# A change to a kernel

A Trainium2 kernel in raw Bass. Each change is traced through the code before it is run; then its result is given, and at the end why.

## The inputs

From the reference program:

~~~python
kernel_name = 'mk_seq_preln_d1_jaxref_r8_4cb5c0'
_drawn_inputs = setup_inputs
def setup_inputs(seed: int=0):
    np.random.seed(seed)
    _w = jnp.asarray
    def _L0_attn_setup():
        import jax, jax.numpy as jnp
        import numpy as np
        HEADS = 16
        DIM_HEAD = 64
        EPS = 1e-08
        key = jax.random.key(seed)
        ks = jax.random.split(key, 5)
        B, N, D = (2, 256, 128)
        inner = HEADS * DIM_HEAD
        return {'x': jax.random.normal(ks[0], (B, N, D), jnp.float32), 'Wq': jax.random.normal(ks[1], (D, inner), jnp.float32) * D ** (-0.5), 'Wkv': jax.random.normal(ks[2], (D, 2 * inner), jnp.float32) * D ** (-0.5), 'Wo': jax.random.normal(ks[3], (inner, D), jnp.float32) * inner ** (-0.5), 'bo': jax.random.normal(ks[4], (D,), jnp.float32) * 0.02}
    _L0_attn_in = _L0_attn_setup()
    def _L0_ffn_setup():
        import jax, jax.numpy as jnp
        import numpy as np
        E, H, I = (8, 128, 64)
        NG, TKG, TOPK = (4, 2, 4)
        SCALE = 2.5
        def _mlp(x, wg, wu, wd):
            return jax.nn.silu(x @ wg) * (x @ wu) @ wd
        key = jax.random.key(seed)
        ks = jax.random.split(key, 8)
        s = 0.02
        return {'hidden_states': jax.random.normal(ks[0], (32, 32, H), jnp.float32), 'gate_w': jax.random.normal(ks[1], (E, H), jnp.float32) * np.float32(np.sqrt(2.0 / H)), 'correction_bias': jnp.zeros((E,), jnp.float32), 'Wg': jax.random.normal(ks[2], (E, H, I), jnp.float32) * s, 'Wu': jax.random.normal(ks[3], (E, H, I), jnp.float32) * s, 'Wd': jax.random.normal(ks[4], (E, I, H), jnp.float32) * s, 'Wg_s': jax.random.normal(ks[5], (H, I), jnp.float32) * s, 'Wu_s': jax.random.normal(ks[6], (H, I), jnp.float32) * s, 'Wd_s': jax.random.normal(ks[7], (I, H), jnp.float32) * s}
    _L0_ffn_in = _L0_ffn_setup()
    _d = {'L0_attn_x': _L0_attn_in['x'], 'L0_attn_Wq': _L0_attn_in['Wq'], 'L0_attn_Wkv': _L0_attn_in['Wkv'], 'L0_attn_Wo': _L0_attn_in['Wo'], 'L0_attn_bo': _L0_attn_in['bo'], 'L0_ffn_gate_w': _L0_ffn_in['gate_w'], 'L0_ffn_correction_bias': _L0_ffn_in['correction_bias'], 'L0_ffn_Wg': _L0_ffn_in['Wg'], 'L0_ffn_Wu': _L0_ffn_in['Wu'], 'L0_ffn_Wd': _L0_ffn_in['Wd'], 'L0_ffn_Wg_s': _L0_ffn_in['Wg_s'], 'L0_ffn_Wu_s': _L0_ffn_in['Wu_s'], 'L0_ffn_Wd_s': _L0_ffn_in['Wd_s']}
    _x0 = _d['L0_attn_x']
    _d['L0_attn_x'] = jax.random.normal(jax.random.fold_in(jax.random.key(seed), 1), (4, 1024, 128), dtype=_x0.dtype)
    del _x0
    return _d
def setup_inputs(seed=0):
    import zlib
    import numpy as np
    out = dict(_drawn_inputs(seed))
    spreads = {'L0_ffn_correction_bias': (0.0, 0.8)}
    factors = {'L0_attn_bo': 2.799,
     'L0_ffn_gate_w': 8.0,
     'L0_ffn_Wg': 8.0,
     'L0_ffn_Wu': 8.0,
     'L0_ffn_Wd': 8.0,
     'L0_ffn_Wg_s': 8.0,
     'L0_ffn_Wu_s': 8.0,
     'L0_ffn_Wd_s': 8.0}
    for name, (base, spread) in spreads.items():
        noise = np.random.default_rng([zlib.crc32(name.encode()), seed]).standard_normal(out[name].shape)
        drawn = base * np.exp(spread * noise) if base else spread * noise
        out[name] = jnp.asarray(drawn.astype(out[name].dtype))
    for name, factor in factors.items():
        out[name] = (out[name] * factor).astype(out[name].dtype)
    return out
~~~

## The kernel

This version passes the check below. Parts that the changes do not touch are left out, as marked.

~~~python
from contextlib import ExitStack
import concourse.bass as bass
from concourse import mybir
from concourse.alu_op_type import AluOpType as ALU
F32 = mybir.dt.float32
F32R = mybir.dt.float32r
ACT = mybir.ActivationFunctionType
AX = mybir.AxisListType
P = 128
BANK = 512
LN_EPS = 1e-5
DEN_EPS = 1e-8
TOPK_EPS = 1e-20
ROUTED_SCALE = 2.5
TOPK, TOP_GROUPS = 4, 2
STEPS = 16
P_SLOTS = 8
LAG_T = 5
LAG_COPY = 4
LAG_PV = (6, 7)
LAG_DOWN = 2
SHARED = {0: ("project", 0), 1: ("q", 0), 3: ("q", 1), 5: ("k", 0), 7: ("k", 1),
          9: ("project", 1), 11: ("v", 0), 13: ("v", 1)}
HIGH_STEPS = (8, 9, 11)
LOW_STEPS = (10, 11, 12)
FILL = {("q", 0): 0, ("q", 1): 1, ("k", 0): 2, ("k", 1): 3, ("v", 0): 4, ("v", 1): 5}
FILLS = len(FILL)
SPLITS = 4
def groups_before(step):
    return sum(1 if s // 2 < 4 else 2 for s in range(step))
GROUPS = groups_before(STEPS)
def at_least(eng, sem, value):
    if isinstance(value, int) and value <= 0:
        return
    eng.wait_ge(sem, value)
def build(nc, x, Wq, Wkv, Wo, bo, gate_wT, bias, Wg, Wu, Wd, Wg_s, Wu_s, Wd_s, out):
    B, N, D = x.shape
    INNER = Wq.shape[1]
    DH = 64
    HP = INNER // P
    PAIRS = B * HP
    TB = N // P
    TILES = B * TB
    TT = TB // 2
    E, _, I = Wg.shape
    EI = E * I
    KD = EI // P
    NG = 4
    GS = E // NG
    QSCALE = float(DH) ** -0.5
    HALF = N // 2
    GT = HALF // P
# ... lines 53 to 55 left out
    STACK_DMAS = 12
# ... lines 57 to 59 left out
    with ctx:
        def sb(name, shape, dt=F32):
            return ctx.enter_context(nc.sbuf_tensor(name, shape, dt))
        def pb(name, shape):
            return ctx.enter_context(nc.psum_tensor(name, shape, F32))
        def sem(name):
            return ctx.enter_context(nc.semaphore(name))
# ... lines 67 to 75 left out
        stream = sb("stream", [P, TILES, D])
# ... lines 77 to 79 left out
        mean = sb("mean", [P, TILES])
        diff = sb("diff", [P, TILES])
        var = sb("var", [P, TILES])
        m2 = sb("m2", [P, TILES])
        std = sb("std", [P, TILES])
        rstd = sb("rstd", [P, TILES])
# ... lines 86 to 105 left out
        ffn_in = [flat[0][i].rearrange("p (t d) -> p t d", d=D) for i in range(2)]
# ... lines 107 to 143 left out
        var_ready = sem("var_ready")
        std_ready = sem("std_ready")
# ... lines 146 to 167 left out
        added = sem("added")
        f_normed = sem("f_normed")
        f_T = sem("f_T")
# ... lines 171 to 193 left out
        CONST_LOADS = 8
        LOADS = 4
        def half(c):
            return slice(c * HALF, (c + 1) * HALF)
        def tile_cols(t):
            return slice(t * P, (t + 1) * P)
        def all_pairs(eng, pair):
            pair(0, 0, True, False, True)
            with eng.Fori(0, (PAIRS - 4) // 2) as i:
                pair(i * 2 + 1, 1, True, True, True)
                pair(i * 2 + 2, 0, True, True, True)
            pair(PAIRS - 3, 1, True, True, True)
            pair(PAIRS - 2, 0, True, True, True)
            pair(PAIRS - 1, 1, True, True, False)
            pair(PAIRS, 0, False, True, False)
        def all_groups(eng, group):
            groups = TILES // GT
            group(-1, 1, False, False, True)
            group(0, 0, True, False, True)
            group(1, 1, True, True, True)
            with eng.Fori(0, (groups - 4) // 2) as i:
                group(i * 2 + 2, 0, True, True, True)
                group(i * 2 + 3, 1, True, True, True)
            group(groups - 2, 0, True, True, True)
            group(groups - 1, 1, True, True, False)
            group(groups, 0, False, True, False)
        def before(g, j, cur, prev):
            if j >= LAG_DOWN:
                return (g, j - LAG_DOWN) if cur else None
            return (g - 1, j - LAG_DOWN + GT) if prev else None
        def parts(parity, i):
            if i < 2:
                return xcur[parity][:, half(i)], x_high[:, half(i)], x_low[:, half(i)]
            return wcur[parity][:, 0:2, :], wqk_high[:], wqk_low[:]
        def splits_after(n, cur):
            return cur and (not isinstance(n, int) or n + 2 < PAIRS)
        def lagging(n, s, lag, cur, prev):
            u = s - lag
            if u >= 0:
                return (n, u, 0) if cur else None
            return (n - 1, u + STEPS, 1) if prev else None
        @block.sync
        def _(sp):
            def load_w(parity, c, done):
                sp.dma_start(wcur[parity][:, 0, :], Wq[:, bass.ds(c, P)]).then_inc(done, 16)
                sp.dma_start(wcur[parity][:, 1, :], Wkv[:, bass.ds(c, P)]).then_inc(done, 16)
                sp.dma_start(wcur[parity][:, 2, :],
                             Wkv[:, INNER:2 * INNER][:, bass.ds(c, P)]).then_inc(done, 16)
            for b in range(B):
                sp.dma_start(stream[:, b * TB:(b + 1) * TB, :],
                             x_t[:, b * TB:(b + 1) * TB, :]).then_inc(x_loaded[b], 16)
                if b == 0:
                    load_w(0, 0, first_w_loaded)
# ... lines 247 to 254 left out
            def load(parity, c, token):
                load_w(parity, c, pair_loaded[parity])
                sp.dma_start(xcur[parity][:], xT[:, bass.ds(token, N)]).then_inc(pair_loaded[parity], 16)
            def place(m):
                if isinstance(m, int):
                    return m % HP * P, m // HP * N
                return (m & (HP - 1)) * P, ((m >> 3) & (B - 1)) * N
            def stack_q(m, parity):
                for rows, part in ((0, q_high), (DH, q_low)):
                    for h in range(2):
                        sp.dma_start(q_stack[parity][rows:rows + DH, h, :].bitcast(F32),
                                     part[h * DH:(h + 1) * DH, :].bitcast(F32)).then_inc(stacked, 16)
            def stack_k(m, parity):
                for stack, part in ((kh_stack, k_high), (kl_stack, k_low)):
                    for rows in (0, DH):
                        for h in range(2):
                            sp.dma_start(stack[parity][rows:rows + DH, h, :].bitcast(F32),
                                         part[h * DH:(h + 1) * DH, :].bitcast(F32)).then_inc(stacked, 16)
            def prepare_q(m, parity):
                at_least(sp, low_ready, m * SPLITS + 2)
                stack_q(m, parity)
            def prepare_k(m, parity):
                at_least(sp, low_ready, m * SPLITS + SPLITS)
                stack_k(m, parity)
# ... lines 279 to 283 left out
            def pair(n, parity, cur, prev, nxt):
                prepare_q(n + 1, 1 - parity)
                if not isinstance(n, int) or n + 2 < PAIRS:
                    load(parity, *place(n + 2))
                prepare_k(n + 1, 1 - parity)
# ... lines 289 to 298 left out
        def _(pool):
# ... lines 300 to 311 left out
            for b in range(B):
                pool.wait_ge(normed_ready, 2 * b + 2)
                nc.gpsimd.tensor_tensor(
                    stream[:, b * TB:(b + 1) * TB, :], stream[:, b * TB:(b + 1) * TB, :],
                    bo_all[:].unsqueeze(1).to_broadcast([P, TB, D]), ALU.add).then_inc(bo_added, 1)
            def low_part(m, parity, i):
                src, high, rest = parts(parity, i)
                pool.wait_ge(parts_high, (m - 1) * 3 + i + 1)
                nc.gpsimd.tensor_tensor(rest, src, high.bitcast(F32), ALU.subtract)\
                    .then_inc(parts_low, 1)
            for i in range(3):
                low_part(1, 1, i)
            def pair(n, parity, cur, prev, nxt):
                if not cur:
                    return
                for s in range(STEPS):
                    t, pr = s // 2, probs[s % P_SLOTS]
                    pool.wait_ge(rden_ready, n * STEPS + s + 1)
                    ins = nc.gpsimd.tensor_tensor(pr[:, 0:P], pr[:, 0:P],
                                                  rden[:, s:s + 1].to_broadcast([P, P]), ALU.mult)
                    if t > 0:
                        ins = nc.gpsimd.tensor_scalar(pr[:, P:(t + 1) * P], pr[:, P:(t + 1) * P],
                                                      rden[:, s:s + 1], 1.0, ALU.mult, ALU.mult)
                    ins.then_inc(scaled, 1)
                    if s in LOW_STEPS and splits_after(n, cur):
                        low_part(n + 2, parity, LOW_STEPS.index(s))
            all_pairs(pool, pair)
            def weigh(g, par, j):
                n = g * GT + j
                pool.wait_ge(f_sig, n + 1)
                if j == 0:
                    pool.wait_ge(f_weight, g + 1)
                sg = sig[j % 2][:, 0:EI].rearrange("p (e i) -> p e i", e=E)
                nc.gpsimd.tensor_tensor(sg, sg, weight[par][:, j, :].unsqueeze(2).to_broadcast([P, E, I]),
                                        ALU.mult).then_inc(f_sigw, 1)
            def low_T(g, par):
                pool.wait_ge(f_T_taken, g + 1)
                nc.gpsimd.tensor_tensor(ffn_T_low[par], ffn_T[par], ffn_T_high[par].bitcast(F32),
                                        ALU.subtract).then_inc(f_T_low, 1)
            def group(g, par, cur, prev, nxt):
                if not cur and nxt:
                    low_T(g + 1, 1 - par)
                for j in range(GT):
                    if cur:
                        weigh(g, par, j)
                    if cur and nxt and j == 1:
                        low_T(g + 1, 1 - par)
            all_groups(pool, group)
        @block.scalar
        def _(sc):
            def take_xT(b):
                for c in range(2):
                    sc.wait_ge(normed_T, b * 2 + c + 1)
                    nc.scalar.copy(xT[:, bass.ds(b * N + c * HALF, HALF)], t_ps[c][:]).then_inc(xT_ready, 1)
            def take(m, parity, what, c, bank=m_ps[:]):
                i = FILL[what, c]
                sc.wait_ge(filled, m * FILLS + i + 1)
                if what == "v":
                    if c == 0:
                        at_least(sc, pv_done, (m - 1) * TT)
                    nc.scalar.copy(v[parity][:, c * 4:(c + 1) * 4, :],
                                   bank.rearrange("p (t d) -> p t d", t=4)).then_inc(act_took, 1)
                    return
                if (what, c) == ("q", 0):
                    at_least(sc, stacked, m * STACK_DMAS * 16)
                high = q_high if what == "q" else k_high
                nc.scalar.activation(high[:, half(c)], bank, ACT.Copy,
                                     scale=QSCALE if what == "q" else 1.0).then_inc(act_took, 1)
            def high_part(m, parity, i):
                if i == 0:
                    sc.wait_ge(pair_loaded[parity], ((m + 1) >> 1) * LOADS * 16)
                    at_least(sc, filled, (m - 1) * FILLS + FILL["k", 1] + 1)
                src, high, _ = parts(parity, i)
                nc.scalar.copy(high, src).then_inc(parts_high, 1)
            sc.wait_ge(var_ready, 1)
            nc.scalar.activation(std[:, 0:TB], var[:, 0:TB], ACT.Sqrt).then_inc(std_ready, 1)
            take_xT(0)
            sc.wait_ge(var_ready, 2)
            nc.scalar.activation(std[:, TB:TILES], var[:, TB:TILES], ACT.Sqrt).then_inc(std_ready, 1)
            for what, c in FILL:
                take(0, 0, what, c, first_bank[what, c])
# ... lines 393 to 396 left out
            def exps(n, s):
                t, slot = s // 2, s % P_SLOTS
                if s >= P_SLOTS:
                    at_least(sc, t_ready, n * GROUPS + groups_before(s - P_SLOTS + 1))
                else:
                    at_least(sc, t_ready, (n - 1) * GROUPS + groups_before(s - P_SLOTS + 1 + STEPS))
                sc.wait_ge(max_ready, n * STEPS + s + 1)
                src, dst = s_ps[s % 2], probs[slot]
                if t > 0:
                    nc.scalar.activation(dst[:, 0:t * P], src[:, 0:t * P], ACT.Exp,
                                         bias=neg_max[:, s:s + 1], accum_out=den_left[:, s:s + 1])
                nc.scalar.activation(dst[:, tile_cols(t)], src[:, tile_cols(t)], ACT.Exp,
                                     bias=neg_max[:, s:s + 1]).then_inc(exp_done, 1)
            def take_T(n, u):
                t, two = u // 2, u // 4
                buf = probsT[two % 2][u % 2]
                at_least(sc, pv_done, n * TT + two - 1)
                for j0 in range(0, t + 1, 4):
                    k = min(4, t + 1 - j0)
                    g = groups_before(u) + j0 // 4
                    sc.wait_ge(t_ready, n * GROUPS + g + 1)
                    nc.scalar.copy(buf[:, j0:j0 + k, tile_cols(t % 2)],
                                   t_ps[g % 2][:, 0:k * P].rearrange("p (j q) -> p j q", q=P))\
                        .then_inc(t_taken, 1)
            def pair(n, parity, cur, prev, nxt):
                for s in range(STEPS):
                    if cur:
                        exps(n, s)
                    late = lagging(n, s, LAG_COPY, cur, prev)
                    if late:
                        take_T(late[0], late[1])
                    if s in HIGH_STEPS and splits_after(n, cur):
                        high_part(n + 2, parity, HIGH_STEPS.index(s))
                    if cur and not nxt and s == 8:
                        sc.wait_ge(w_wide_loaded, 2 * 16)
                        sc.wait_ge(stacked, PAIRS * STACK_DMAS * 16)
                        nc.scalar.copy(w_high[:], w_wide).then_inc(w_high_ready, 1)
                    if s in SHARED and nxt and SHARED[s][0] != "project":
                        take(n + 1, 1 - parity, *SHARED[s])
            all_pairs(sc, pair)
            sc.wait_ge(var_ready, 3)
            nc.scalar.activation(std[:], var[:], ACT.Sqrt).then_inc(std_ready, 1)
            def route_copy(g, par):
                sc.wait_ge(f_T, g + 1)
                at_least(sc, f_up, (g - 1) * GT)
                nc.scalar.copy(ffn_T[par], t_ps[0][:])
                nc.scalar.copy(ffn_T_high[par], t_ps[0][:]).then_inc(f_T_taken, 1)
            def route_score(g, par):
                at_least(sc, f_weight, g - 1)
                nc.scalar.activation(scores[par][:].rearrange("p t e -> p (t e)"),
                                     logits_ps, ACT.Sigmoid).then_inc(f_scores, 1)
            def expert(g, j):
                n, k = g * GT + j, j % 2
                sc.wait_ge(f_gates, n + 1)
                at_least(sc, f_silu, n - 1)
                nc.scalar.activation(sig[k][:, 0:EI], s_ps[k][:, 0:EI], ACT.Sigmoid).then_inc(f_sig, 1)
            def expert_shared(g, j):
                n, k = g * GT + j, j % 2
                nc.scalar.activation(sig[k][:, EI:EI + I], sh_ps[k][:, 0:I],
                                     ACT.Sigmoid).then_inc(f_sig_shared, 1)
            def expert_T(g, j):
                n, k = g * GT + j, j % 2
                at_least(sc, f_down, n - 1)
                sc.wait_ge(f_actT, n + 1)
                nc.scalar.copy(actT[k][:, 0:EI], t_ps[0][:])
                nc.scalar.copy(actT[k][0:I, EI:EI + P], sh_ps[k][0:I, 2 * I:2 * I + P])\
                    .then_inc(f_actT_taken, 1)
            def group(g, par, cur, prev, nxt):
                if not cur and nxt:
                    route_copy(g + 1, 1 - par)
                    sc.wait_ge(f_logits, 1)
                    route_score(g + 1, 1 - par)
                for j in range(GT):
                    late = before(g, j, cur, prev)
                    if cur:
                        expert(g, j)
                    if late:
                        expert_T(*late)
                    if cur:
                        sc.wait_ge(f_up, g * GT + j + 1)
                    if cur and nxt and j == 1:
                        route_score(g + 1, 1 - par)
                    if cur:
                        expert_shared(g, j)
                    if cur and nxt and j == 0:
                        route_copy(g + 1, 1 - par)
                    if prev and j == 2:
                        store(g - 1, 1 - par)
            def store(g, par):
                sc.wait_ge(f_result, g * GT + GT)
                sc.dma_start(out_t[:, bass.ds(g * GT, GT), :],
                             result[par].rearrange("p (t d) -> p t d", d=D)).then_inc(stored[par], 16)
            all_groups(sc, group)
            for done in stored:
                sc.wait_ge(done, TILES // GT // 2 * 16)
        @block.vector
        def _(dve):
            links = [0]
            def link(ins):
                links[0] += 1
                ins.then_inc(stat_link, 1)
                dve.wait_ge(stat_link, links[0])
            def spread(first, end):
                some = slice(first, end)
                me, mo = stats[:, some, 1], stats[:, some, 4]
                nc.vector.tensor_tensor(mean2[:, some], me, mo, ALU.add)
                nc.vector.tensor_tensor(diff[:, some], me, mo, ALU.subtract)
                link(nc.vector.tensor_tensor(m2[:, some], stats[:, some, 2], stats[:, some, 5], ALU.add))
                nc.vector.tensor_scalar(mean[:, some], mean2[:, some], 0.5, None, ALU.mult)
                link(nc.vector.scalar_tensor_tensor(var[:, some], diff[:, some], 0.25, diff[:, some],
                                                    ALU.mult, ALU.mult))
                link(nc.vector.scalar_tensor_tensor(var[:, some], m2[:, some], 1.0 / D, var[:, some],
                                                    ALU.mult, ALU.add))
                nc.vector.tensor_scalar(var[:, some], var[:, some], LN_EPS, None, ALU.add)\
                    .then_inc(var_ready, 1)
            def statistics(tiles):
                for t in tiles:
                    last = nc.vector.bn_stats(stats[:, t, :], stream[:, t, :])
                return last
            def normalise(b):
                for c in range(2):
                    if b > 0:
                        dve.wait_ge(normed_T, 2 * b - 1 + c)
                    for t in range(4 * c, 4 * c + 4):
                        tile = b * TB + t
                        last = nc.vector.tensor_scalar(normed[:, t, :], stream[:, tile, :],
                                                       mean[:, tile:tile + 1], rstd[:, tile:tile + 1],
                                                       ALU.subtract, ALU.mult)
                    last.then_inc(normed_ready, 1)
            def low(m, what, c, bank=m_ps[:]):
                dve.wait_ge(act_took, m * FILLS + FILL[what, c] + 1)
                high, rest = (q_high, q_low) if what == "q" else (k_high, k_low)
                nc.vector.scalar_tensor_tensor(
                    rest[:, half(c)], bank, QSCALE if what == "q" else 1.0,
                    high[:, half(c)].bitcast(F32), ALU.mult, ALU.subtract).then_inc(low_ready, 1)
            dve.wait_ge(x_loaded[0], 16)
            link(statistics(range(TB)))
            spread(0, TB)
            dve.wait_ge(std_ready, 1)
            link(nc.vector.reciprocal(rstd[:, 0:TB], std[:, 0:TB]))
            normalise(0)
            for b in range(1, B):
                dve.wait_ge(x_loaded[b], 16)
                last = statistics(range(b * TB, (b + 1) * TB))
            link(last)
            spread(TB, TILES)
            dve.wait_ge(std_ready, 2)
            link(nc.vector.reciprocal(rstd[:, TB:TILES], std[:, TB:TILES]))
            for what, c in FILL:
                if what != "v":
# ... lines 547 to 550 left out
            def row_max(n, s):
                dve.wait_ge(s_ready, n * STEPS + s + 1)
                nc.vector.tensor_reduce(neg_max[:, s:s + 1], s_ps[s % 2][:], AX.X, ALU.max,
                                        negate=True).then_inc(max_ready, 1)
            def diagonal(n, s):
                dve.wait_ge(exp_done, n * STEPS + s + 1)
                blk = probs[s % P_SLOTS][:, tile_cols(s // 2)]
                nc.vector.scalar_tensor_tensor(blk, blk, 1.0, causal[:], ALU.mult, ALU.mult,
                                               accum_out=den_diag[:, s:s + 1]).then_inc(diag_done, 1)
            def denominator(n, s):
                dve.wait_ge(diag_done, n * STEPS + s + 1)
                if s // 2 > 0:
                    ins = nc.vector.tensor_scalar(den[:, s:s + 1], den_left[:, s:s + 1],
                                                  den_diag[:, s:s + 1], DEN_EPS, ALU.add, ALU.add)
                else:
                    ins = nc.vector.tensor_scalar(den[:, s:s + 1], den_diag[:, s:s + 1], DEN_EPS,
                                                  None, ALU.add)
                ins.then_inc(den_summed, 1)
            def invert(n, s):
                dve.wait_ge(den_summed, n * STEPS + s + 1)
                nc.vector.reciprocal(rden[:, s:s + 1], den[:, s:s + 1]).then_inc(rden_ready, 1)
            def take_heads(n, c):
                dve.wait_ge(pv_done, n * TT + 2 * (c + 1))
                nc.vector.tensor_copy(heads[:, half(c)], o_ps[:]).then_inc(o_taken, 1)
            def add(n, c):
                dve.wait_ge(projected, n * 2 + c + 1)
                b = n // HP if isinstance(n, int) else (n >> 3) & (B - 1)
                dst = stream[:, bass.ds(b * TB + 4 * c, 4), :]
                nc.vector.tensor_tensor(dst, m_ps[:].rearrange("p (t d) -> p t d", t=4), dst,
                                        ALU.add).then_inc(added, 1)
            def pair(n, parity, cur, prev, nxt):
                if cur and not prev:
                    dve.wait_ge(bo_added, B)
                for s in range(STEPS):
                    if prev and s - 1 in SHARED and SHARED[s - 1][0] == "project":
                        add(n - 1, SHARED[s - 1][1])
                    if cur and s == 15:
                        take_heads(n, 0)
                    if prev and s == 7:
                        take_heads(n - 1, 1)
                    if cur:
                        row_max(n, s)
                    late = lagging(n, s, 2, cur, prev)
                    if late:
                        denominator(late[0], late[1])
                    late1 = lagging(n, s, 1, cur, prev)
                    if late1:
                        diagonal(late1[0], late1[1])
                    if late:
                        invert(late[0], late[1])
                    if nxt and FILL.get(SHARED.get(s - 1), FILLS) < SPLITS:
                        low(n + 1, *SHARED[s - 1])
                    if cur and not nxt and s == 13:
                        dve.wait_ge(w_high_ready, 1)
                        nc.vector.tensor_tensor(w_low[:], w_wide, w_high[:].bitcast(F32),
                                                ALU.subtract).then_inc(w_low_ready, 1)
                    if cur and not nxt and s < 3 * TB // 2:
                        statistics(range(2 * s, 2 * s + 2))
            all_pairs(dve, pair)
            dve.wait_ge(added, 2 * PAIRS)
            link(statistics(range(TILES - TB, TILES)))
            spread(0, TILES)
            dve.wait_ge(std_ready, 3)
            link(nc.vector.reciprocal(rstd[:], std[:]))
            def norm_group(g, par):
                at_least(dve, f_T, g - 1)
                for j in range(GT):
                    tile = g * GT + j
                    if isinstance(tile, int):
                        src = stream[:, tile, :]
                        mu, rs = mean[:, tile:tile + 1], rstd[:, tile:tile + 1]
                    else:
                        src = stream[:, bass.ds(tile, 1), :].rearrange("p a d -> p (a d)")
                        mu, rs = mean[:, bass.ds(tile, 1)], rstd[:, bass.ds(tile, 1)]
                    last = nc.vector.tensor_scalar(ffn_in[par][:, j, :], src, mu, rs,
                                                   ALU.subtract, ALU.mult)
                last.then_inc(f_normed, 1)
            def then(g, step, ins):
                ins.then_inc(g_link, 1)
                dve.wait_ge(g_link, g * ROUTE_LINKS + step)
            def compare(g, step, values, n, tie, above, lower):
                other = values.unsqueeze(2).to_broadcast([P, GT, n, n])
                own = values.unsqueeze(3).to_broadcast([P, GT, n, n])
                nc.vector.tensor_tensor(above[:], other, own, ALU.is_gt)
                then(g, step, nc.vector.tensor_tensor(tie[:], other, own, ALU.is_equal))
                then(g, step + 1, nc.vector.tensor_tensor(
                    tie[:], tie[:], lower.unsqueeze(1).to_broadcast([P, GT, n, n]), ALU.mult))
            def rank(g, step, tie, above, rank_):
                then(g, step, nc.vector.tensor_tensor(above[:], above[:], tie[:], ALU.add))
                then(g, step + 1, nc.vector.tensor_reduce(rank_[:], above[:], AX.X, ALU.add))
            ROUTE_LINKS = 15
            by_group = biased[:].rearrange("p t (g s) -> p t g s", s=GS)
            def route_groups(g, par):
                dve.wait_ge(f_scores, g + 1)
                then(g, 1, nc.vector.tensor_tensor(
                    biased[:], scores[par][:], bias_all[:].unsqueeze(1).to_broadcast([P, GT, E]), ALU.add))
                then(g, 2, nc.vector.tensor_tensor(group_score[:], by_group[:, :, :, 0],
                                                   by_group[:, :, :, 1], ALU.add))
                compare(g, 3, group_score[:], NG, tie_g, above_g, earlier[:, 0:NG, 0:NG])
                rank(g, 5, tie_g, above_g, rank_g)
            def route_experts(g, par):
                then(g, 7, nc.vector.tensor_scalar(keep_g[:], rank_g[:], float(TOP_GROUPS), None,
                                                   ALU.is_lt))
                then(g, 8, nc.vector.tensor_tensor(
                    choice[:].rearrange("p t (g s) -> p t g s", s=GS), by_group,
                    keep_g[:].unsqueeze(3).to_broadcast([P, GT, NG, GS]), ALU.mult))
                compare(g, 9, choice[:], E, tie_e, above_e, earlier[:])
            def route_ranks(g, par):
                rank(g, 11, tie_e, above_e, rank_e)
            def route_weights(g, par):
                then(g, 13, nc.vector.scalar_tensor_tensor(picked[:], rank_e[:], float(TOPK),
                                                           scores[par][:], ALU.is_lt, ALU.mult))
                then(g, 14, nc.vector.tensor_reduce(total[:], picked[:], AX.X, ALU.add))
                then(g, 15, nc.vector.tensor_scalar(total[:], total[:], TOPK_EPS, None, ALU.add))
                nc.vector.reciprocal(rtotal[:], total[:]).then_inc(f_rtotal, 1)
                dve.wait_ge(f_rtotal, g + 1)
                at_least(dve, f_sigw, (g - 1) * GT)
                nc.vector.scalar_tensor_tensor(weight[par][:], picked[:], ROUTED_SCALE,
                                               rtotal[:].unsqueeze(2).to_broadcast([P, GT, E]),
                                               ALU.mult, ALU.mult).then_inc(f_weight, 1)
            def activate(g, j):
                n, k = g * GT + j, j % 2
                dve.wait_ge(f_sigw, n + 1)
                at_least(dve, f_actT, n - 1)
                nc.vector.tensor_tensor(act[k][:, 0:EI], s_ps[k][:, 0:EI], sig[k][:, 0:EI], ALU.mult)
                dve.wait_ge(f_sig_shared, n + 1)
                nc.vector.tensor_tensor(act[k][:, EI:EI + I], sh_ps[k][:, 0:I],
                                        sig[k][:, EI:EI + I], ALU.mult).then_inc(f_silu, 1)
                dve.wait_ge(f_silu, n + 1)
                nc.vector.tensor_tensor(act[k][:, 0:EI], s_ps[k][:, EI:2 * EI], act[k][:, 0:EI], ALU.mult)
                nc.vector.tensor_tensor(act[k][:, EI:EI + I], sh_ps[k][:, I:2 * I],
                                        act[k][:, EI:EI + I], ALU.mult).then_inc(f_act, 1)
            def finish(g, par, j):
                n = g * GT + j
                dve.wait_ge(f_down, n + 1)
                if j == 0:
                    at_least(dve, stored[par], (g >> 1) * 16)
                if isinstance(n, int):
                    src = stream[:, n, :]
                else:
                    src = stream[:, bass.ds(n, 1), :].rearrange("p a d -> p (a d)")
                nc.vector.tensor_tensor(result[par][:, tile_cols(j)], t_ps[1][:, 0:P], src, ALU.add)\
                    .then_inc(f_result, 1)
            def group(g, par, cur, prev, nxt):
                if not cur and nxt:
                    norm_group(g + 1, 1 - par)
                    norm_group(g + 2, par)
                    route_groups(g + 1, 1 - par)
                    route_experts(g + 1, 1 - par)
                    route_ranks(g + 1, 1 - par)
                    route_weights(g + 1, 1 - par)
                for j in range(GT):
                    if cur and j == 3 and (not isinstance(g, int) or g + 2 < TILES // GT):
                        norm_group(g + 2, par)
                    if cur and nxt and j == 1:
                        route_groups(g + 1, 1 - par)
                    if cur and nxt and j == 2:
                        route_experts(g + 1, 1 - par)
                    if cur and nxt and j == 3:
                        route_ranks(g + 1, 1 - par)
                        route_weights(g + 1, 1 - par)
                    if cur:
                        activate(g, j)
                    late = before(g, j, cur, prev)
                    if late:
                        finish(late[0], par if j >= LAG_DOWN else 1 - par, late[1])
            all_groups(dve, group)
        @block.tensor
        def _(pe):
            pe.wait_ge(consts_done, 1)
            def transpose_x(b):
                for c in range(2):
                    pe.wait_ge(normed_ready, 2 * b + c + 1)
                    if b > 0:
                        pe.wait_ge(xT_ready, 2 * b - 1 + c)
                    for j in range(4):
                        last = nc.tensor.transpose(t_ps[c][:, tile_cols(j)], normed[:, 4 * c + j, :],
                                                   ident[:])
                    last.then_inc(normed_T, 1)
            def fill(m, parity, what, c, x, bank=m_ps[:], first=False):
                if what == "v":
                    for j in range(4):
                        last = nc.tensor.matmul(bank[:, tile_cols(j)], x[:, tile_cols(4 * c + j)],
                                                wcur[parity][:, 2, :], start=True, stop=True)
                elif first:
                    last = nc.tensor.matmul(bank, wcur[parity][:, 0 if what == "q" else 1, :],
                                            x[:, half(c)], start=True, stop=True)
                else:
                    w = 0 if what == "q" else 1
                    nc.tensor.matmul(bank, wqk_high[:, w, :], x_high[:, half(c)], start=True, stop=False)
                    nc.tensor.matmul(bank, wqk_high[:, w, :], x_low[:, half(c)], start=False, stop=False)
                    last = nc.tensor.matmul(bank, wqk_low[:, w, :], x_high[:, half(c)], start=False,
                                            stop=True)
                last.then_inc(filled, 1)
            transpose_x(0)
            pe.wait_ge(first_w_loaded, 3 * 16)
# ... lines 747 to 751 left out
            def scores_of(n, parity, s):
                t, h = s // 2, s % 2
                if s == 0:
                    pe.wait_ge(stacked, (n * STACK_DMAS + STACK_DMAS) * 16)
                at_least(pe, exp_done, n * STEPS + s - 1)
                qs = q_stack[parity][:, h, tile_cols(t)]
                for c in range(2):
                    nc.tensor.matmul(s_ps[s % 2][:, half(c)], qs, kh_stack[parity][:, h, half(c)],
                                     start=True, stop=False)
                    last = nc.tensor.matmul(s_ps[s % 2][:, half(c)], qs, kl_stack[parity][:, h, half(c)],
                                            start=False, stop=True)
                last.then_inc(s_ready, 1)
            def transposes(n, u):
                pe.wait_ge(scaled, n * STEPS + u + 1)
                t = u // 2
                for j0 in range(0, t + 1, 4):
                    g = groups_before(u) + j0 // 4
                    at_least(pe, t_taken, n * GROUPS + g - 1)
                    for j in range(j0, min(j0 + 4, t + 1)):
                        last = nc.tensor.transpose(t_ps[g % 2][:, tile_cols(j - j0)],
                                                   probs[u % P_SLOTS][:, tile_cols(j)], ident[:])
                    last.then_inc(t_ready, 1)
            def values(n, parity, two, part):
                both, second = slice(two % 2 * 2 * P, (two % 2 + 1) * 2 * P), tile_cols(two % 2 * 2 + 1)
# ... lines 776 to 797 left out
            def project(n, c):
                pe.wait_ge(o_taken, n * 2 + c + 1)
                if isinstance(n, int):
                    w = wo[:, n % HP, :]
                else:
                    w = wo[:].rearrange("p k d -> p (k d)")[:, bass.ds((n & (HP - 1)) * D, D)]
                for j in range(4):
                    last = nc.tensor.matmul(m_ps[:, tile_cols(j)], heads[:, tile_cols(4 * c + j)],
                                            w, start=True, stop=True)
                last.then_inc(projected, 1)
            def shared(n, parity, s, cur, prev, nxt):
                what, c = SHARED[s]
# ... lines 810 to 812 left out
                if (what, c) == ("project", 0):
                    if cur:
                        pe.wait_ge(act_took, n * FILLS + FILLS)
                    else:
                        pe.wait_ge(added, 2 * (n - 1))
                elif (what, c) == ("q", 0):
                    if prev:
                        pe.wait_ge(added, 2 * (n - 1) + 1)
                    else:
                        pe.wait_ge(act_took, FILLS)
                elif (what, c) == ("project", 1):
                    if nxt:
                        pe.wait_ge(low_ready, (n + 1) * SPLITS + SPLITS)
                    else:
                        pe.wait_ge(added, 2 * (n - 1) + 1)
                elif (what, c) == ("v", 0):
                    if prev:
                        pe.wait_ge(added, 2 * n)
                    else:
                        pe.wait_ge(low_ready, (n + 1) * SPLITS + SPLITS)
# ... lines 833 to 842 left out
            def pair(n, parity, cur, prev, nxt):
                for s in range(STEPS):
                    if cur:
                        scores_of(n, parity, s)
                    late = lagging(n, s, LAG_T, cur, prev)
                    if late:
                        transposes(late[0], late[1])
                    for part in range(2):
                        late = lagging(n, s, LAG_PV[part], cur, prev)
                        if late and late[1] % 4 == 3:
                            values(late[0], parity ^ late[2], late[1] // 4, part)
                    if s in SHARED:
                        shared(n, parity, s, cur, prev, nxt)
            all_pairs(pe, pair)
            def route_T(g, par):
                pe.wait_ge(f_normed, g + 1)
                at_least(pe, f_actT_taken, (g - 1) * GT - 1)
                for j in range(GT):
                    last = nc.tensor.transpose(t_ps[0][:, tile_cols(j)], ffn_in[par][:, j, :], ident[:])
                last.then_inc(f_T, 1)
            def route_logits(g, par):
                pe.wait_ge(f_T_taken, g + 1)
                for j in range(GT):
                    last = nc.tensor.matmul(logits_ps[:, j * E:(j + 1) * E], ffn_T[par][:, tile_cols(j)],
                                            wgate[:], start=True, stop=True)
                return last
            def wide(g, par, j, c):
                k, cols = j % 2, slice(c * EI, (c + 1) * EI)
                high, rest = ffn_T_high[par][:, tile_cols(j)], ffn_T_low[par][:, tile_cols(j)]
                nc.tensor.matmul(s_ps[k][:, cols], high, w_high[:, cols], start=True, stop=False)
                nc.tensor.matmul(s_ps[k][:, cols], high, w_low[:, cols], start=False, stop=False)
                return nc.tensor.matmul(s_ps[k][:, cols], rest, w_high[:, cols], start=False, stop=True)
            def gates(g, par, j):
                n = g * GT + j
                if j == 0:
                    pe.wait_ge(f_T_low, g + 1)
                at_least(pe, f_silu, n - 1)
                wide(g, par, j, 0).then_inc(f_gates, 1)
            def ups(g, par, j, route):
                n, k = g * GT + j, j % 2
                at_least(pe, f_act, n - 1)
                wide(g, par, j, 1)
                at_least(pe, f_actT_taken, n - 1)
                if route:
                    route_logits(g + 1, 1 - par)
                nc.tensor.matmul(sh_ps[k][:, 0:2 * I], ffn_T[par][:, tile_cols(j)], wshared[:],
                                 start=True, stop=True).then_inc(f_up, 1)
            def act_T(g, j, routed):
                n, k = g * GT + j, j % 2
                pe.wait_ge(f_act, n + 1)
                at_least(pe, f_actT_taken, n)
                at_least(pe, f_T_taken, routed)
                for b in range(KD):
                    nc.tensor.transpose(t_ps[0][:, tile_cols(b)], act[k][:, tile_cols(b)], ident[:])
                nc.tensor.transpose(sh_ps[k][0:I, 2 * I:2 * I + P], act[k][:, EI:EI + I], ident[:])\
                    .then_inc(f_actT, 1)
            def down(g, j):
                n, k = g * GT + j, j % 2
                pe.wait_ge(f_actT_taken, n + 1)
                at_least(pe, f_result, n)
                for b in range(KD):
                    nc.tensor.matmul(t_ps[1][:, 0:P], actT[k][:, tile_cols(b)], wd[:, b, :],
                                     start=(b == 0), stop=False)
                nc.tensor.matmul(t_ps[1][:, 0:P], actT[k][0:I, EI:EI + P], wd[0:I, KD, :],
                                 start=False, stop=True).then_inc(f_down, 1)
            def group(g, par, cur, prev, nxt):
                if not cur and nxt:
                    route_T(g + 1, 1 - par)
                    route_logits(g + 1, 1 - par).then_inc(f_logits, 1)
                    pe.wait_ge(f_scores, 1)
                for j in range(GT):
                    late = before(g, j, cur, prev)
                    if cur:
                        gates(g, par, j)
                    if late:
                        act_T(*late, g + 2 if (nxt and j >= 1) else g + 1 if cur else g)
                    if cur:
                        ups(g, par, j, nxt and j == 1)
                    if cur and nxt and j == 0:
                        route_T(g + 1, 1 - par)
                    if late:
                        down(*late)
            pe.wait_ge(w_low_ready, 1)
            all_groups(pe, group)
_INS = ["L0_attn_x", "L0_attn_Wq", "L0_attn_Wkv", "L0_attn_Wo", "L0_attn_bo", "L0_ffn_gate_w",
        "L0_ffn_correction_bias", "L0_ffn_Wg", "L0_ffn_Wu", "L0_ffn_Wd", "L0_ffn_Wg_s",
        "L0_ffn_Wu_s", "L0_ffn_Wd_s"]
def kernel(**inputs):
    import concourse.bacc as bacc
    import numpy as np
    from concourse.bass_utils import run_bass_kernel_spmd
    nc = bacc.Bacc("TRN2", target_bir_lowering=False, num_devices=1)
    arrays, args = {}, []
    for name in _INS:
        a = np.asarray(inputs[name])
        if name == "L0_ffn_gate_w":
            a = a.T
        a = np.ascontiguousarray(a)
        arrays[f"in_{name}"] = a
        args.append(nc.dram_tensor(f"in_{name}", a.shape, mybir.dt.from_np(a.dtype),
                                   kind="ExternalInput").ap())
    out = nc.dram_tensor("out", inputs["L0_attn_x"].shape, F32, kind="ExternalOutput").ap()
# ... lines 945 to 948 left out
~~~

## The check

Each version is built for the chip and then run in the instruction-level simulator with its race detector on. The run must end, and the outputs must be finite and agree with the reference within bounds. A version can fail by a data race, a semaphore race, a deadlock, NaN or inf, wrong values, a read of memory that it has not written, or a refusal by the build. The simulator fills memory that was never written with NaN and refuses most reads of bytes that still belong to an earlier tile.

## Change 1, to the kernel above

~~~diff
--- before.py
+++ after.py
@@ -425,6 +425,10 @@
                     late = lagging(n, s, LAG_COPY, cur, prev)
                     if late:
                         take_T(late[0], late[1])
+                    if not cur and s == LAG_COPY:
+                        sc.wait_ge(var_ready, 3)
+                        nc.scalar.activation(std[:, 0:TILES - TB], var[:, 0:TILES - TB],
+                                             ACT.Sqrt).then_inc(std_ready, 1)
                     if s in HIGH_STEPS and splits_after(n, cur):
                         high_part(n + 2, parity, HIGH_STEPS.index(s))
                     if cur and not nxt and s == 8:
@@ -434,8 +438,6 @@
                     if s in SHARED and nxt and SHARED[s][0] != "project":
                         take(n + 1, 1 - parity, *SHARED[s])
             all_pairs(sc, pair)
-            sc.wait_ge(var_ready, 3)
-            nc.scalar.activation(std[:], var[:], ACT.Sqrt).then_inc(std_ready, 1)
             def route_copy(g, par):
                 sc.wait_ge(f_T, g + 1)
                 at_least(sc, f_up, (g - 1) * GT)
@@ -464,14 +466,17 @@
             def group(g, par, cur, prev, nxt):
                 if not cur and nxt:
                     route_copy(g + 1, 1 - par)
+                    sc.wait_ge(var_ready, 4)
+                    nc.scalar.activation(std[:, TILES - TB:TILES], var[:, TILES - TB:TILES],
+                                         ACT.Sqrt).then_inc(std_ready, 1)
                     sc.wait_ge(f_logits, 1)
                     route_score(g + 1, 1 - par)
                 for j in range(GT):
                     late = before(g, j, cur, prev)
-                    if cur:
-                        expert(g, j)
                     if late:
                         expert_T(*late)
+                    if cur:
+                        expert(g, j)
                     if cur:
                         sc.wait_ge(f_up, g * GT + j + 1)
                     if cur and nxt and j == 1:
@@ -578,6 +583,19 @@
                 dst = stream[:, bass.ds(b * TB + 4 * c, 4), :]
                 nc.vector.tensor_tensor(dst, m_ps[:].rearrange("p (t d) -> p t d", t=4), dst,
                                         ALU.add).then_inc(added, 1)
+            def norm_group(g, par):
+                at_least(dve, f_T, g - 1)
+                for j in range(GT):
+                    tile = g * GT + j
+                    if isinstance(tile, int):
+                        src = stream[:, tile, :]
+                        mu, rs = mean[:, tile:tile + 1], rstd[:, tile:tile + 1]
+                    else:
+                        src = stream[:, bass.ds(tile, 1), :].rearrange("p a d -> p (a d)")
+                        mu, rs = mean[:, bass.ds(tile, 1)], rstd[:, bass.ds(tile, 1)]
+                    last = nc.vector.tensor_scalar(ffn_in[par][:, j, :], src, mu, rs,
+                                                   ALU.subtract, ALU.mult)
+                last.then_inc(f_normed, 1)
             def pair(n, parity, cur, prev, nxt):
                 if cur and not prev:
                     dve.wait_ge(bo_added, B)
@@ -588,6 +606,13 @@
                         take_heads(n, 0)
                     if prev and s == 7:
                         take_heads(n - 1, 1)
+                    if not cur and s == 3:
+                        spread(0, TILES - TB)
+                    if not cur and s == 8:
+                        dve.wait_ge(std_ready, 3)
+                        link(nc.vector.reciprocal(rstd[:, 0:TILES - TB], std[:, 0:TILES - TB]))
+                        norm_group(0, 0)
+                        norm_group(1, 1)
                     if cur:
                         row_max(n, s)
                     late = lagging(n, s, 2, cur, prev)
@@ -609,22 +634,9 @@
             all_pairs(dve, pair)
             dve.wait_ge(added, 2 * PAIRS)
             link(statistics(range(TILES - TB, TILES)))
-            spread(0, TILES)
-            dve.wait_ge(std_ready, 3)
-            link(nc.vector.reciprocal(rstd[:], std[:]))
-            def norm_group(g, par):
-                at_least(dve, f_T, g - 1)
-                for j in range(GT):
-                    tile = g * GT + j
-                    if isinstance(tile, int):
-                        src = stream[:, tile, :]
-                        mu, rs = mean[:, tile:tile + 1], rstd[:, tile:tile + 1]
-                    else:
-                        src = stream[:, bass.ds(tile, 1), :].rearrange("p a d -> p (a d)")
-                        mu, rs = mean[:, bass.ds(tile, 1)], rstd[:, bass.ds(tile, 1)]
-                    last = nc.vector.tensor_scalar(ffn_in[par][:, j, :], src, mu, rs,
-                                                   ALU.subtract, ALU.mult)
-                last.then_inc(f_normed, 1)
+            spread(TILES - TB, TILES)
+            dve.wait_ge(std_ready, 4)
+            link(nc.vector.reciprocal(rstd[:, TILES - TB:TILES], std[:, TILES - TB:TILES]))
             def then(g, step, ins):
                 ins.then_inc(g_link, 1)
                 dve.wait_ge(g_link, g * ROUTE_LINKS + step)
@@ -693,8 +705,6 @@
                     .then_inc(f_result, 1)
             def group(g, par, cur, prev, nxt):
                 if not cur and nxt:
-                    norm_group(g + 1, 1 - par)
-                    norm_group(g + 2, par)
                     route_groups(g + 1, 1 - par)
                     route_experts(g + 1, 1 - par)
                     route_ranks(g + 1, 1 - par)
@@ -709,11 +719,11 @@
                     if cur and nxt and j == 3:
                         route_ranks(g + 1, 1 - par)
                         route_weights(g + 1, 1 - par)
-                    if cur:
-                        activate(g, j)
                     late = before(g, j, cur, prev)
                     if late:
                         finish(late[0], par if j >= LAG_DOWN else 1 - par, late[1])
+                    if cur:
+                        activate(g, j)
             all_groups(dve, group)
         @block.tensor
         def _(pe):
@@ -908,14 +918,15 @@
             def group(g, par, cur, prev, nxt):
                 if not cur and nxt:
                     route_T(g + 1, 1 - par)
+                    pe.wait_ge(added, 2 * PAIRS)
                     route_logits(g + 1, 1 - par).then_inc(f_logits, 1)
                     pe.wait_ge(f_scores, 1)
                 for j in range(GT):
                     late = before(g, j, cur, prev)
-                    if cur:
-                        gates(g, par, j)
                     if late:
                         act_T(*late, g + 2 if (nxt and j >= 1) else g + 1 if cur else g)
+                    if cur:
+                        gates(g, par, j)
                     if cur:
                         ups(g, par, j, nxt and j == 1)
                     if cur and nxt and j == 0:
~~~

### Trace

1. The hunks, in order.
- Scalar `pair`: a Sqrt of `std[:, 0:24]` at `s == LAG_COPY` when `not cur`. It waits `var_ready` 3 and increments `std_ready`. The full Sqrt after `all_pairs` goes.
- Scalar `group`: in the prologue, a Sqrt of tiles 24..31 between `route_copy` and the `f_logits` wait. In the loop, `expert_T` now precedes `expert`.
- Vector: `norm_group` is defined earlier with the same body. In the last `pair`, `spread(0, 24)` comes at s=3. At s=8 come the reciprocal and `norm_group(0,0)`, `norm_group(1,1)`. The tail shrinks to tiles 24..31 with `std_ready` 4.
- Vector `group`: the two prologue norms go, and `finish` precedes `activate`.
- Tensor `group`: a wait `added >= 2 * PAIRS` before the first `route_logits`, and `act_T` before `gates`.

2. Sizes: B=4, N=1024, TB=8, TILES=32, PAIRS=32, TT=4, GT=4, 8 groups, EI=512. In `all_pairs` only `pair(PAIRS, 0, False, True, False)` has `not cur`. The new blocks are therefore emitted once, outside `Fori`, and `links[0]` still counts in program order.

3. Are the inputs of `spread(0, 24)` ready? `statistics(range(2 * s, 2 * s + 2))` for s=0..11 of pair 31 writes stats of tiles 0..23. Batches 0..2 received their last add from pair 23, on the same engine. The final write is at the end of step 11. The Trainium skill warns that the engine does not make its own read-after-write safe without a semaphore. At step 13 `denominator(31, 11)` waits for `diag_done` of `diagonal(31, 11)`, issued in step 12 behind the statistics. VectorE is strict FIFO, so the stats have landed. More such waits follow in steps 14, 15 and in pair 32. The read is ordered.

4. Inside `spread`, `mean2` and `diff` precede the linked `m2`, and `mean` precedes two linked `var` writes. The last `var` write increments `var_ready` to 3. Old readers of `var[0:24]` were the first two Sqrts, which VectorE awaited through `std_ready` 1 and 2. Old readers of `std` are reciprocals issued before this increment, with links between. These overwrites are ordered.

5. Can the last pair deadlock? ScalarE runs `take_T(31, 12..15)` at s=0..3, and at s=4 `lagging` returns None, so no copy remains behind the new wait. VectorE reaches s=3 after `add(31, 0)` at s=1. That needs `project(31, 0)` at PE step 0, which waits `added >= 62` and `o_taken >= 63`. The latter comes from `take_heads(31, 0)` at s=15 of pair 31. PE's transposes before it need only earlier Pool and ScalarE work. At s=7 `take_heads(31, 1)` waits `pv_done >= 128`, which needs ScalarE copies up to u=15, all issued before its Sqrt. At s=8 `std_ready` 3 arrives from s=4. PE step 9 waits `added >= 63`, met by the s=1 add, and s=10 then adds. No cycle is present.

6. Do the early norms write bytes still in use? `ffn_in` is `flat[0][i]`, whose definition is in the lines left out. Before s=8 VectorE waited `pv_done >= 128`. Each matmul of the scores and values, and each transpose of `probs`, is earlier in PE order and so complete. Pool's scaling and ScalarE's exps and copies are also behind it. The remaining PE read is `project(31, 1)`, of `heads` and `wo`. Only an alias of `ffn_in` with one of those would collide, and no printed line shows one. Their data is stream tiles 0..7, with `rstd` linked and `mean` ordered by the links in `spread`.

7. `f_normed` becomes 1 then 2, as the removed calls gave. Later `norm_group(g + 2)` at j=3 starts with g=0, group 2, value 3. The count and order are unchanged.

8. PE can now reach `route_T(0, 0)` before the final add. It writes `t_ps[0]`. The wait `f_normed >= 1` passes through `std_ready` 3, issued after the last `take_T`, so the previous reader of that bank is done. `route_T` follows `project(31, 1)` on PE, so `f_T` also implies those reads of `heads` are complete. ScalarE's early writes of `ffn_T` and Pool's `ffn_T_low` follow `f_T`.

9. Does early `route_logits` overwrite the final projection? The placement of `logits_ps` is left out. Even if it shares the `m_ps` bank, `pe.wait_ge(added, 2 * PAIRS)` means value 64, which is after `add(31, 1)` has read `m_ps`. If it shares `o_ps`, `project` waited `o_taken >= 64`. Either placement is covered by a printed wait.

10. Tail statistics: VectorE waits `added` 64, links the stats of 24..31, spreads, sets `var_ready` 4 and waits `std_ready` 4. ScalarE reaches its wait after `route_copy(0)`, which needs `f_T` 1. That needs `f_normed` 1 from s=8 and `w_low_ready` from pair 31. PE's later `added` wait does not hold up `f_T`. ScalarE then satisfies `std_ready` 4 before waiting for `f_logits`. VectorE goes on to `route_groups(0)` and waits `f_scores` 1. The chain terminates. Each of `var_ready` and `std_ready` has one incrementing engine, and `rstd[24:32]` is linked before any norm uses it.

11. Group loop, with n = 4g+j and late item n-2. PE order is now `act_T(n-2)`, `gates(n)`, `ups(n)`, optional `route_T`, `down(n-2)`. ScalarE order is `expert_T(n-2)`, `expert(n)`, wait `f_up`, and the rest. VectorE order is `finish(n-2)`, `activate(n)`. First trips n=0,1 have no late item and run as before.

12. Trip n=2 by hand: `act_T(0)` needs `f_act` 1 (activate 0) and, since j>=1, `f_T_taken` 2. ScalarE made `route_copy(1)` at j=0. It sets `f_actT` 1, which releases `expert_T(0)`, giving `f_actT_taken` 1. `gates(2)` needs `f_silu` 1. `ups(2)` needs `f_act` 1 and `f_actT_taken` 1. Then `down(0)` gives `f_down` 1, `finish(0)` runs, and `activate(2)` follows. No PE instruction before `down(0)` requires VectorE's `activate(2)`, so the moved `finish` only delays it.

13. Middle trip g=3, j=1, n=13: VectorE waits `f_scores >= 5` in `route_groups(4)` before `finish(11)`. ScalarE needs `f_up` 14. PE `ups(13)` asks `f_act` 12 and `f_actT_taken` 12. `activate(11)` is done, and `expert_T(11)` needs `f_down` 10 from `down(9)`, in PE step 11. PE's preceding `down(10)` asks `f_result` 10, `finish(9)`, done in VectorE step 11. `act_T(11)` asks `f_T_taken` 5, made in ScalarE's j=0. All are earlier work.

14. Pool at j=0 needs `f_weight`, made at j=3 of the previous group, while `route_weights` asks `f_sigw` only for completed groups. At j=2, ScalarE's `store(g - 1)` asks `f_result` 4g, from the finish in step j=1. `finish` of j=0 asks an earlier store of that parity, issued a group ago. Last call, g=8: `act_T(7,2)` and `act_T(7,3)` ask `f_T_taken` 8, and both finishes run, so `store(7)` at j=2 has `f_result` 32.

15. Bank safety after reordering: `t_ps[0]` is overwritten by `act_T` only after the previous copy (`f_actT_taken`) and the route copy. `sh_ps[k]` is overwritten by `ups(n)` after `f_actT_taken >= n-1`. Its transpose half waits `f_act`, so VectorE is off the bank. `s_ps[k]` first half is freed by `f_silu`, and the second half, another bank since EI=512, by `f_act`. `t_ps[1]` waits `f_result`. `sig[k]` is overwritten under `f_silu`, and `act[k]` under `f_actT`. These guards travelled with their functions.

16. Forecast: no fault is found on printed lines. The riskiest new access is the s=8 write of `ffn_in` before the final projection. `dve.wait_ge(pv_done, n * TT + 2 * (c + 1))` closes it against the attention buffers, with the hidden alias the remaining doubt. The early logits are closed by `added >= 64`. The version is expected to pass.

Verdict before the run: it passes the check (chance of passing: 84 in 100).

### Result

The version passed the check.

## Why change 1 passed

A near version deadlocked:

~~~text
DeadlockException: Deadlock detected!
simulate(): machine quiescent with 13 timeline(s) still parked — deadlock:
  Core 0: ACT waits for PE, PE waits for PL, PL waits for DVE, DVE waits for ACT.
  The program has branches, so an instruction said to be still to come may never run.
  Core 0: ACT is stuck at I-1896 (TensorCopy, kernel.py:418): t_ready (Sem130) is 764 and must be >= 765. PE I-6162 (Matmult, kernel.py:781) would add 1, but comes 4 instructions after I-6158, where PE is stuck; 3 more instructions would add to it.
  Core 0: PE is stuck at I-6158 (EventSemaphore, just before kernel.py:781): scaled (Sem129) is 510 and must be >= 511. PL I-663 (TensorScalarPtr, kernel.py:333)
~~~

From that version to this one:

~~~diff
--- before.py
+++ after.py
@@ -598,8 +598,4 @@
                 last.then_inc(f_normed, 1)
             def pair(n, parity, cur, prev, nxt):
-                if not cur:
-                    spread(0, TILES - TB)
-                    dve.wait_ge(std_ready, 3)
-                    link(nc.vector.reciprocal(rstd[:, 0:TILES - TB], std[:, 0:TILES - TB]))
                 if cur and not prev:
                     dve.wait_ge(bo_added, B)
@@ -611,5 +607,9 @@
                     if prev and s == 7:
                         take_heads(n - 1, 1)
+                    if not cur and s == 3:
+                        spread(0, TILES - TB)
                     if not cur and s == 8:
+                        dve.wait_ge(std_ready, 3)
+                        link(nc.vector.reciprocal(rstd[:, 0:TILES - TB], std[:, 0:TILES - TB]))
                         norm_group(0, 0)
                         norm_group(1, 1)
~~~

The new `dve.wait_ge(std_ready, 3)` in the last pair could most easily have broken. ScalarE issues the matching Sqrt at `s == LAG_COPY`, behind `take_T(31, 12)` to `take_T(31, 15)` at s=0..3. The copies of u=14 and u=15 need transposes, which need Pool's `scaled`, which needs `rden_ready` from `invert(31, 14)` and `invert(31, 15)`. VectorE issues those two in the same last pair, at s=0 and s=1.

Here `spread` is under `if not cur and s == 3:` and the wait under `s == 8`, so both inverts are issued first. ScalarE drains its copies, runs the Sqrt at s=4 and releases the wait.

The near version put the wait ahead of the step loop. Its message fits exactly: `scaled` is 510 and must be 511 = 31·16+14+1. `t_ready` is 764 and must be 765 = 31·24+20+1, the group of `take_T(31, 14)`. The cycle ACT, PE, PL, DVE, ACT is closed by VectorE waiting for a Sqrt that stands behind that copy.

The rule comes from the code and the message: each engine's block runs in order, so a wait must not precede work that its signal depends on. Only the position of the block differs between the two versions.

The trace in hindsight. The forecast was right. Step 5 decided it: it placed the Sqrt behind the last copies and the VectorE wait at s=8. Its sentence that PE's transposes "need only earlier Pool and ScalarE work" covers only those ahead of `project(31, 0)`, up to u=11, and it does not trace the later ones. Those of u=14 and u=15 need VectorE's `invert` at s=0 and s=1 of this same pair, through `rden_ready` and `scaled`. That is the link on which the near version deadlocked, so the central reason was missing. Step 16 called the `ffn_in` write the riskiest access instead.

Steps 6 and 9 touch placements in left-out lines. Step 9 argued each case from printed waits, while step 6 left an alias open. The pass shows that the simulator reported no collision for `ffn_in`. It settles nothing about a chip, which is not run.

To carry over. When a cross-engine wait is moved into the tail of a software pipeline, list the lagging work that the waiting engine still has to issue there, and check that the awaited signal does not stand behind that work on any engine in the chain.
